# A change to a kernel

A Trainium2 kernel in raw Bass. Each change is traced through the code before it is run; then its result is given, and at the end why.

## The inputs

The reference program's inputs, by name, type and shape:

~~~text
L0_attn_X: float32 [8, 512, 256]
L0_attn_Wq: float32 [256, 1024]
L0_attn_Wk: float32 [256, 256]
L0_attn_Wv: float32 [256, 256]
L0_attn_Wpost: float32 [1024, 256]
L0_ffn_gate_w: float32 [64, 256]
L0_ffn_gate_bias: float32 [64]
L0_ffn_w_gate: float32 [64, 256, 128]
L0_ffn_w_up: float32 [64, 256, 128]
L0_ffn_w_down: float32 [64, 128, 256]
L1_attn_ln_g: float32 [256]
L1_attn_ln_b: float32 [256]
L1_attn_W_in: float32 [1024, 256]
L1_attn_W_x: float32 [96, 512]
L1_attn_W_dt: float32 [512, 64]
L1_attn_b_dt: float32 [512]
L1_attn_W_out: float32 [256, 512]
L1_attn_conv_w: float32 [512, 1, 4]
L1_attn_conv_b: float32 [512]
L1_attn_A_log: float32 [512, 16]
L1_attn_D_param: float32 [512]
L1_attn_alpha: float32 [1]
L1_ffn_W_in: float32 [2040, 256]
L1_ffn_b_in: float32 [2040]
L1_ffn_W_out: float32 [256, 2040]
~~~

## The kernel

This version passes the check below. Parts that the changes do not touch are left out, as marked.

~~~python
import concourse.bass as bass
from concourse import mybir
from contextlib import ExitStack
import itertools
import numpy as np
NB, SEQ, DM = 8, 512, 256
P = 128
TILES = SEQ // P
NT = NB * TILES
KC = DM // P
HEADS, GROUPS, HD = 16, 4, 64
HPG = HEADS // GROUPS
# ... lines 13 to 23 left out
TREES, DEPTH = 8, 7
# ... lines 25 to 34 left out
RING_S_ATT, RING_P, RING_STAT = 3, 4, 4
RING_W = 4
LAG_EXP, LAG_T, LAG_AV, LAG_RAN = 1, 2, 4, 5
PAIRS, PAIR_STEPS = HEADS // 2, 2 * TILES
# ... lines 39 to 54 left out
    def wait_ge(self, sem, value):
        if value > self.seen.get(sem.name, 0):
            self.engine.wait_ge(sem, value)
            self.seen[sem.name] = value
# ... lines 59 to 124 left out
ATT_STEPS = HEADS * TILES
EXP_LN_SET = 6
def in_order(E):
    def attention(b):
# ... lines 129 to 137 left out
        for n in range(ATT_STEPS + LAG_RAN):
# ... lines 139 to 347 left out
    at = [0]
    def beside(b, k, sides, ahead):
        at[0] = k
# ... lines 351 to 429 left out
def build_program(nc, X, Wq, Wk, Wv, Wpost, gateT, gate_bias, w_gate, w_up, w_down, ln_gb, WinT, WxT, WdtT,
# ... lines 431 to 456 left out
    Wk_sb = sb("Wk_sb", [P, KC, GROUPS * 2 * HD])
    Wv_sb = sb("Wv_sb", [P, KC, GROUPS * HD])
# ... lines 459 to 469 left out
    V_sb = sb("V_sb", [P, TILES, GROUPS * HD])
    Pr = sb("Pr", [P, RING_P, SEQ])
    PT = sb("PT", [P, RING_P, TILES, P])
    AT = sb("AT", [P, HEADS // 2, SEQ])
    negmax = sb("negmax", [P, RING_STAT])
    rowsum, rowrec, rowinv = sb("rowsum", [P, 2, PAIR_STEPS]), sb("rowrec", [P, PAIR_STEPS]), sb("rowinv", [P, PAIR_STEPS, HD])
# ... lines 476 to 487 left out
    at = [0]
# ... lines 489 to 525 left out
    masked = [Pr[:, 0, :], Pr[:, 1, :], Pr[:, 2, :], PT[:, 0, :, :].rearrange("p b c -> p (b c)")]
    dec_sb = PT[:, 1, :, :].rearrange("p b c -> p (b c)").bitcast(bf16).rearrange("p (a b) -> p a b", b=SEQ)
# ... lines 528 to 532 left out
    bank = [ctx.enter_context(nc.psum_tensor(f"bank{i}", [P, SEQ], fp32)) for i in range(8)]
    PROBT, AV, SIDE = 3, 4, 5
    PROJ = PROBT
# ... lines 536 to 559 left out
    (att_norm, att_tr, att_xT, att_vmm, att_v, att_kmm, att_qmm, att_k, att_q, att_scored, att_max, att_exp, att_inv,
     att_invmm, att_invbc, att_turned, att_pt, att_av, att_at, att_postmm, att_s) = (sem("att_" + n) for n in (
# ... lines 562 to 616 left out
    def att_place(n):
        return n // PAIR_STEPS, n % PAIR_STEPS // 2, n % 2
    block = ctx.enter_context(nc.Block())
    @block.sync
    def _(sp):
# ... lines 622 to 624 left out
        class Sync(Parts):
# ... lines 626 to 672 left out
            def tree_w(self, b, kind, r):
                place, use = r % RING_W, b * TREES + r
                w.wait_ge(att_scored, ATT_STEPS * attended(b))
                if place >= 2:
                    w.wait_ge(att_av, ATT_STEPS // 2 * attended(b))
# ... lines 678 to 680 left out
                for half in range(2):
                    lo = r * NODES + half * INNER
                    if kind == "in":
                        sp.dma_start(tree_in[place][half], ffn_WinT[:, lo:lo + P].rearrange("(c p) n -> p c n", p=P)).then_inc(tree_in_w[place], 16)
                    else:
                        sp.dma_start(tree_out[place][half], ffn_WoutT[lo:lo + P, :]).then_inc(tree_out_w[place], 16)
# ... lines 687 to 740 left out
    def _(act):
# ... lines 742 to 746 left out
        class Scalar(Parts):
# ... lines 748 to 754 left out
            def first_turn(self, b, c):
                w.wait_ge(first_tr, 2 * b + c + 1)
                w.wait_ge(first_logits, b - 1)
                act.copy(xT_first[b % 2][:, c, :], bank[SIDE][:, :]).then_inc(first_xT, 1)
            def first(self, b):
                w.wait_ge(first_logits, b + 1)
                act.activation(whole(scores[:, b * TILES:(b + 1) * TILES, :]), bank[SIDE][:, 0:TILES * EXPERTS], ACT.Sigmoid).then_inc(first_scores, 1)
            def ssm_weights(self):
                w.wait_ge(route_idx, PARTS)
                for dst, src in ((WinT_sb, WinT), (WxT_sb, WxT), (WoutT_sb, WoutT)):
                    act.dma_start(dst[:, :, :], src.rearrange("(c p) n -> p c n", p=P)).then_inc(w_ssm, 16)
                act.dma_start(WdtT_sb[:, :], WdtT).then_inc(w_ssm, 16)
            def table(self, t):
                t -= LAG_IDS
                if not 0 <= t < NT:
                    return
                hot = one_hot[:, t % RING_H, 1, :].bitcast(bf16)
                ids = [one_hot[:, t % RING_H, 2 + i, :].bitcast(bf16) for i in range(2)]
                w.wait_ge(tab_low, t + 1)
                w.wait_ge(tab_mm, t - RING_H + 1)
                act.activation(ids[0], hot, ACT.Identity, scale=tab_id).then_inc(tab_ids, 1)
                act.activation(ids[1], hot, ACT.Copy, scale=float(t)).then_inc(tab_ids, 1)
            def a_const(self):
                w.wait_ge(w_small, W_SMALL)
                act.activation(A_sb[:, :, :], A_sb[:, :, :], ACT.Exp).then_inc(a_exp, 1)
            def att_ready(self, b, half):
                xa, first = s_sb[:, b % 2], slice(b * TILES, (b + 1) * TILES)
                w.wait_ge(pool_rsqrt, 2 * (stats_first(b) + 1))
                w.wait_ge(x_att[b % 2], 16 * (b // 2 + 1))
                normalise(half, xa, xa, stats0[:, first, 1], stats0[:, first, 2]).then_inc(att_norm, 1)
            def cmb_norm(self, b, half):
                w.wait_ge(pool_rsqrt, 2 * (stats_x1(b) + 1))
                w.wait_ge(tree_tr, 2 * b)
                w.wait_ge(ssm_norm, 2 * b)
                normalise(half, xn1, x1[:, b % 2], lnm[:, b % 2, 1, :], lnm[:, b % 2, 4, :]).then_inc(x1_norm, 1)
            def ssm_norm(self, b, half):
                w.wait_ge(pool_rsqrt, 2 * (stats_ssm(b) + 1))
                w.wait_ge(x1_norm, 2 * (b + 1))
                if b == 0:
                    for i in range(2):
                        w.wait_ge(y_out[i], 16 * EXPERTS // 2)
                else:
                    w.wait_ge(ssm_outmm, TILES * (b - 1))
                normalise(half, z_sb[b % 2], xn1, lnm[:, b % 2, 3, :], lnm[:, b % 2, 5, :]).then_inc(ssm_norm, 1)
            def ssm_pre(self, b):
                w.wait_ge(ssm_gate, gated(b, CB))
                for half in range(2):
                    normalise(half, fin_sb, x1[:, b % 2], lnm[:, b % 2, 1, :], lnm[:, b % 2, 4, :]).then_inc(ssm_pre, 1)
            def att_begin(self, b):
                for c in range(KC):
                    w.wait_ge(att_tr, 2 * b + c + 1)
                    w.wait_ge(att_av, ATT_STEPS // 2 * b)
                    if b >= 2:
                        w.wait_ge(tree_proj, 2 * TREES * (b - 1))
                    act.copy(xaT[:, c, :], bank[2 + c][:, :]).then_inc(att_xT, 1)
            def att_v(self, b, i):
                if i % 2:
                    w.wait_ge(att_vmm, 2 * b + i // 2 + 1)
                    act.copy(V_sb[:, i - 1:i + 1, :].rearrange("p a b -> p (a b)"), bank[2 + i // 2][:, :]).then_inc(att_v, 1)
            def copy_k(self, b, g, bk):
                w.wait_ge(att_kmm, GROUPS * b + g + 1)
                w.wait_ge(att_scored, ATT_STEPS // GROUPS * (GROUPS * b + g - 1))
                act.activation(Kp[:, g % 2, :], bank[bk][:, :], ACT.Copy, scale=HD ** -0.5).then_inc(att_k, 1)
            def copy_q(self, b, p, bk):
                w.wait_ge(att_qmm, PAIRS * b + p + 1)
                w.wait_ge(att_scored, PAIR_STEPS * (PAIRS * b + p - 1))
                act.copy(Qp[:, p % 2, :], bank[bk][:, :]).then_inc(att_q, 1)
            def att_lead(self, b, j):
                if j == 0:
                    self.copy_k(b, 0, K_LEAD)
                else:
                    self.copy_q(b, 0, Q_LEAD)
            def att_step(self, b, n):
                m = n - LAG_EXP
                if 0 <= m < ATT_STEPS:
                    p, i, j = att_place(m)
                    place = b * ATT_STEPS + m
                    w.wait_ge(att_max, place + 1)
                    w.wait_ge(att_turned, place - RING_P + 1 if m >= RING_P else b * ATT_STEPS)
                    if m < RING_P and b >= 2:
                        w.wait_ge(tree_proj, 2 * TREES * (b - 1))
                    act.activation(Pr[:, m % RING_P, :], bank[m % RING_S_ATT][:, :], ACT.Exp, bias=negmax[:, m % RING_STAT:m % RING_STAT + 1],
                                   accum_out=rowsum[:, p % 2, 2 * i + j:2 * i + j + 1]).then_inc(att_exp, 1)
                p, at = n // PAIR_STEPS, n % PAIR_STEPS
                if at == 1 and p >= 1:
# ... lines 840 to 845 stand in the diff
                    act.copy(inv_bc[:, :], bank[PROJ][:, :]).then_inc(att_invbc, 1)
                if at == 4 and p + 1 < PAIRS:
# ... lines 848 to 859 stand in the diff
                    w.wait_ge(exp_wide, n + 1)
                    w.wait_ge(exp_hidden, n - 1)
                    w.wait_ge(weights_out, 16 * PARTS)
                    act.activation(sg[:, n % 2, :], bank[MB][:, 0:CAP], ACT.Tanh, scale=0.5).then_inc(exp_gated, 1)
                n -= LAG_NARROW - LAG_WIDEN
                if 0 <= n < EXPERTS:
                    w.wait_ge(exp_narrow, n + 1)
                    w.wait_ge(y_out[n % 2], 16 * (n // 2))
                    g, own = n // PER_GROUP, n % PER_GROUP
                    w.wait_ge(wy_in[g % 2], 16 * (g // 2 + 1))
                    for h in range(2):
                        ins = act.activation(ye[:, n % 2, h, :], bank[SIDE][:, h * DM:(h + 1) * DM], ACT.Identity, scale=wy[:, g % 2, own, h:h + 1])
                    ins.then_inc(exp_y, 1)
                    w.wait_ge(exp_y, n + 1)
                    act.dma_start(ybuf[n * CAP:(n + 1) * CAP, :].rearrange("(c p) d -> p c d", p=P), ye[:, n % 2, :, :]).then_inc(y_out[n % 2], 16)
            def cmb_silu(self, b):
                for i in range(TILES):
                    w.wait_ge(gathered[i], 16 * TOPK * (b + 1))
                act.activation(whole(acc_sb), whole(acc_sb), ACT.Silu).then_inc(cmb_silu, 1)
            def tree_begin(self, b):
                for c in range(KC):
                    w.wait_ge(tree_tr, 2 * b + c + 1)
                    w.wait_ge(att_postmm, TILES * attended(b))
                    w.wait_ge(tree_turn, 2 * b)
                    act.copy(xT1[:, c, :], bank[c][:, :]).then_inc(tree_xT, 1)
            def tree_b(self, b, r):
                if r >= TREES:
                    return
                for half, m in ((1, P), (0, INNER)):
                    k = 2 * (r % 2) + half
                    w.wait_ge(tree_logit, 2 * (b * TREES + r) + 2 - half)
                    if half == 0:
                        w.wait_ge(tree_dec, b * TREES + r + 1)
                    w.wait_ge(tree_mask, 2 * (b * TREES + r - 2) + half + 1 if r >= 2 else 2 * b * TREES)
                    act.activation(act_sb[0:m, k, :], bank[half][0:m, :], ACT.Silu,
                                   bias=ffn_b_sb[0:m, 2 * r + half:2 * r + half + 1]).then_inc(tree_act, 1)
            def tree_o(self, b):
                w.wait_ge(tree_proj, 2 * TREES * (b + 1))
                for c in range(KC):
                    act.copy(oT[:, c, :], bank[3 + c][:, :]).then_inc(tree_oT, 1)
            def tree_g(self, b):
                for j in range(2):
                    w.wait_ge(tree_turn, 2 * b + j + 1)
                    w.wait_ge(ssm_fin, 3 * TILES * b)
                    act.activation(g1[:, 2 * j:2 * j + 2, :].rearrange("p a b -> p (a b)"), bank[j][:, :], ACT.Silu).then_inc(tree_g1, 1)
            def ssm_scale(self, b, c):
                w.wait_ge(ssm_tr, 2 * b + c + 1)
                w.wait_ge(ssm_resmm, CB * (b - 1))
                act.activation(hT[:, b % 2, c, :], bank[SIDE][:, :], ACT.Identity, scale=ln_gb_sb[:, 0, c:c + 1],
                               bias=ln_gb_sb[:, 1, c:c + 1]).then_inc(ssm_h, 1)
            def ssm_tap(self, b, cb):
                w.wait_ge(ssm_in, CB * b + cb + 1)
                act.activation(xy[:, b % 2, cb, :], bank[SIDE][:, :], ACT.Identity, scale=chan_sb[:, cb, DCONV - 1:DCONV],
                               bias=chan_sb[:, cb, DCONV:DCONV + 1]).then_inc(ssm_tap, 1)
            def ssm_tanh(self, b, cb):
                w.wait_ge(ssm_conv, (DCONV - 1) * (CB * b + cb + 1))
                w.wait_ge(ssm_xs, CB * b + cb - 1)
                w.wait_ge(ssm_fin, 3 * TILES * (b - 1))
                act.activation(res_sb[:, cb % 2, :], xy[:, b % 2, cb, :], ACT.Tanh, scale=0.5).then_inc(ssm_tanh, 1)
            def ssm_half(self, b):
                w.wait_ge(ssm_xdmm, b + 1)
                w.wait_ge(ssm_dtmm, CB * b)
                w.wait_ge(bc_out, 16 * b)
                act.activation(xd[0:DTR + 2 * DS, :], bank[SIDE][0:DTR + 2 * DS, :], ACT.Copy, scale=SILU_HALF).then_inc(ssm_xd, 1)
            def ssm_abs(self, b, cb):
                w.wait_ge(ssm_dtmm, CB * b + cb + 1)
                w.wait_ge(ssm_input, scanned(b, cb))
                act.activation(u_sb[:, size_slot(b, cb), :], bank[SIDE][:, :], ACT.Abs, bias=chan_sb[:, cb, DCONV + 1:DCONV + 2]).then_inc(ssm_abs, 1)
                w.wait_ge(ssm_decay, scanned(b, cb))
                act.activation(dt_sb[:, size_slot(b, cb), :], bank[SIDE][:, :], ACT.Identity, bias=chan_sb[:, cb, DCONV + 1:DCONV + 2]).then_inc(ssm_raw, 1)
            def ssm_soft(self, b, part):
                places = [whole(u_sb[:, own, :]) for own, _ in size_runs(b, part)]
                w.wait_ge(ssm_abs, CB * b + sum(SIZE_PARTS[part]))
                for u in places:
                    ins = act.activation(u, u, ACT.Exp, scale=-1.0)
                ins.then_inc(ssm_soft, 1)
                w.wait_ge(ssm_soft, 2 * (len(SIZE_PARTS) * b + part) + 1)
                if part == 0:
                    act.add_instruction(mybir.InstLoadActFuncSet(name=nc.get_next_instruction_name(), engine=act.engine, act_func_set_id=EXP_LN_SET))
                for u in places:
# ... lines 940 to 976 left out
    def _(dve):
# ... lines 978 to 1008 left out
        class Vector(Parts):
# ... lines 1010 to 1029 left out
            def att_step(self, b, n):
                m = n - LAG_EXP
                if 0 <= m < ATT_STEPS:
                    w.wait_ge(att_scored, b * ATT_STEPS + m + 1)
                    dve.tensor_reduce(negmax[:, m % RING_STAT:m % RING_STAT + 1], bank[m % RING_S_ATT][:, :], AX.X, ALU.max, negate=True).then_inc(att_max, 1)
                p, at = n // PAIR_STEPS - 1, n % PAIR_STEPS
                if p < 0:
                    return
                use = PAIRS * b + p
                if at == 1:
                    w.wait_ge(att_exp, PAIR_STEPS * (use + 1))
                    w.wait_ge(att_inv, use)
                    dve.reciprocal(rowrec[:, :], rowsum[:, p % 2, :]).then_inc(att_rec, 1)
                if at == LAG_AV:
                    w.wait_ge(att_av, TILES * (use + 1))
                    w.wait_ge(att_invbc, use + 1)
# ... lines 1046 to 1261 left out
            def tree_b(self, b, r):
                if r < TREES:
                    w.wait_ge(tree_logit, 2 * (b * TREES + r) + 2)
                    w.wait_ge(tree_path, 2 * (b * TREES + r - 1) if r >= 2 else 2 * b * TREES)
                    w.wait_ge(att_av, ATT_STEPS // 2 * attended(b))
# ... lines 1267 to 1270 left out
            def mask(self, b, r, half):
# ... lines 1272 to 1275 left out
                w.wait_ge(att_turned, ATT_STEPS * attended(b))
                w.wait_ge(att_av, ATT_STEPS // 2 * attended(b))
# ... lines 1278 to 1397 left out
                pool.dma_start(x1[:, b % 2, own, :], X[b].rearrange("(t p) d -> p t d", p=P)[:, own, :], accum_op=ALU.add).then_inc(x_cmb[b % 2], 16)
            def cmb_rsqrt(self, b):
                rsqrt(stats_x1(b), *(lnm[:, b % 2, i, :] for i in (0, 1, 4)))
            def ssm_rsqrt(self, b):
                rsqrt(stats_ssm(b), *(lnm[:, b % 2, i, :] for i in (2, 3, 5)))
            def ssm_step(self, g):
                if g < NB * SCAN:
                    b, cb, _, load = ssm_place(g)
                    w.wait_ge(ssm_u, len(SIZE_PARTS) * b + PART_OF[cb] + 1)
                    w.wait_ge(b_in[load % RING_BC], 16 * (load // RING_BC + 1))
                    if g >= RING_S:
                        w.wait_ge(*summed(g - RING_S))
                    pool.tensor_tensor(st_sb[:, g % RING_S, :], u_sb[:, size_slot(b, cb), :], B_sb[:, load % RING_BC, :], ALU.mult).then_inc(ssm_input, 1)
                m = g - LAG_C
                if 0 <= m < NB * SCAN and c_by_pool(m):
                    v, load = st_sb[:, m % RING_S, :], ssm_place(m)[3]
                    w.wait_ge(ssm_scan, m + 1)
                    w.wait_ge(c_in[load % RING_BC], 16 * (load // RING_BC + 1))
                    pool.tensor_tensor(v, v, C_sb[:, load % RING_BC, :], ALU.mult).then_inc(ssm_c_pool, 1)
                m = g - LAG_SUM
                if 0 <= m < NB * SCAN and m % PAIR_CB == PAIR_CB - 1:
                    b, cb, _, _ = ssm_place(m)
                    first = (m - PAIR_CB + 1) % RING_S
                    w.wait_ge(ssm_c_pool, c_pool_before(m + 1))
                    w.wait_ge(ssm_c_dve, c_dve_before(m + 1))
                    w.wait_ge(ssm_base, CB * b + cb + 1)
                    if m >= CB:
                        w.wait_ge(*summed(m - CB))
                    pool.dma_start(whole(xy[:, b % 2, cb - PAIR_CB + 1:cb + 1, :]), whole(st_sb[:, first:first + PAIR_CB, :]),
                                   accum_op=ALU.add).then_inc(ssm_sum[cb // PAIR_CB], 16)
        in_order(Pool())
    @block.tensor
    def _(pe):
        w = Gate(pe)
        def turn(src, banks, done):
            w.wait_ge(pool_const, 2)
            for c in range(KC):
                for i in range(TILES):
                    ins = pe.transpose(bank[banks[c]][:, i * P:(i + 1) * P], src[:, i, c * P:(c + 1) * P], ident[:, :])
                ins.then_inc(done, 1)
        class Tensor(Parts):
            def first_turn(self, b, c):
                w.wait_ge(pool_const, 2)
                w.wait_ge(first_norm, b + 1)
                w.wait_ge(first_scores, b)
                w.wait_ge(first_xT, 2 * b + c)
                for i in range(TILES):
                    ins = pe.transpose(bank[SIDE][:, i * P:(i + 1) * P], xn_all[:, b * TILES + i, c * P:(c + 1) * P], ident[:, :])
                ins.then_inc(first_tr, 1)
            def first(self, b):
                w.wait_ge(first_xT, 2 * (b + 1))
                w.wait_ge(w_first, W_FIRST)
                for i in range(TILES):
                    for c in range(KC):
                        ins = pe.matmul(bank[SIDE][:, i * EXPERTS:(i + 1) * EXPERTS], xT_first[b % 2][:, c, i * P:(i + 1) * P], gw_sb[:, c, :],
                                        start=(c == 0), stop=(c == KC - 1))
                ins.then_inc(first_logits, 1)
            def att_begin(self, b):
                w.wait_ge(att_norm, 2 * (b + 1))
                w.wait_ge(att_s, TILES * b)
                w.wait_ge(pool_const, 2)
                for c in range(KC):
                    if b >= 2:
                        w.wait_ge(*((tree_oT, 2 * (b - 2) + 1) if c else (tree_mask, 2 * TREES * (b - 1))))
                    for i in range(TILES):
                        ins = pe.transpose(bank[2 + c][:, i * P:(i + 1) * P], s_sb[:, b % 2, i, c * P:(c + 1) * P], ident[:, :])
                    ins.then_inc(att_tr, 1)
            def att_v(self, b, i):
                bk = 2 + i // 2
                w.wait_ge(att_xT, 2 * (b + 1))
                w.wait_ge(w_att, W_ATT)
                for c in range(KC):
                    ins = pe.matmul(bank[bk][:, (i % 2) * DM:(i % 2 + 1) * DM], xaT[:, c, i * P:(i + 1) * P], Wv_sb[:, c, :],
                                    start=(c == 0), stop=(c == KC - 1))
                if i % 2:
                    ins.then_inc(att_vmm, 1)
            def product(self, weight, bk):
                for c in range(KC):
                    ins = pe.matmul(bank[bk][:, :], weight[:, c, :], xaT[:, c, :], start=(c == 0), stop=(c == KC - 1))
                return ins
# ... lines 1478 to 1489 stand in the diff
                w.wait_ge(att_exp, b * ATT_STEPS)
                if b >= 2:
                    w.wait_ge(tree_g1, 2 * (b - 1))
                if j == 0:
                    self.product(Wk_sb[:, :, 0:P], K_LEAD).then_inc(att_kmm, 1)
                else:
                    self.product(Wq_sb[:, :, 0:P], Q_LEAD).then_inc(att_qmm, 1)
            def score(self, b, n):
                for m in (n, n + 1):
                    p, i, j = att_place(m)
                    if m >= RING_S_ATT:
                        w.wait_ge(att_exp, b * ATT_STEPS + m - RING_S_ATT + 1)
                    else:
                        w.wait_ge(att_v, 2 * b + 1 if m < 2 else 2 * (b + 1))
                        w.wait_ge(att_exp, b * ATT_STEPS)
                        if b >= 2:
                            w.wait_ge(tree_g1, 2 * (b - 1))
                    w.wait_ge(att_q, PAIRS * b + p + 1)
                    w.wait_ge(att_k, GROUPS * b + p // 2 + 1)
                    own = slice(j * HD, (j + 1) * HD)
                    pe.matmul(bank[m % RING_S_ATT][:, :], Qp[own, p % 2, i * P:(i + 1) * P], Kp[own, p // 2 % 2, :], start=True, stop=True).then_inc(att_scored, 1)
            def turn_p(self, b, m):
                p, at = (m + LAG_T) // PAIR_STEPS, (m + LAG_T) % PAIR_STEPS
# ... lines 1513 to 1521 stand in the diff
            def values(self, b, m, chunks):
                p, i, _ = att_place(m)
                w.wait_ge(att_pt, b * ATT_STEPS + m + 2)
                w.wait_ge(att_at, PAIRS * b + p)
                if b >= 2:
                    w.wait_ge(tree_oT, 2 * (b - 1))
                g = p // 2
                for c in chunks:
                    for j in range(2):
                        ins = pe.matmul(bank[AV][j * HD:(j + 1) * HD, i * P:(i + 1) * P], V_sb[:, c, g * HD:(g + 1) * HD], PT[:, (m + j) % RING_P, c, :],
                                        start=(c == 0), stop=(c == TILES - 1))
                if c == TILES - 1:
                    ins.then_inc(att_av, 1)
            def spread(self, b, p):
# ... lines 1536 to 1547 stand in the diff
                    if self.other(b, p, at) and 0 <= n - LAG_AV < ATT_STEPS:
# ... lines 1549 to 1556 stand in the diff
                if at == 2 and p >= 1:
                    self.spread(b, p - 1)
                if at == 4 and p + 1 < PAIRS:
                    self.product_q(b, p + 1)
                if at == 6 and p + 1 < PAIRS and p % 2:
                    self.product_k(b, (p + 1) // 2)
                return self.has_other(p, at)
            def att_post(self, b, i):
                bk = 2 + i % 2
                w.wait_ge(att_at, HEADS // 2 * (b + 1))
                w.wait_ge(att_exp, ATT_STEPS * (b + 1))
                w.wait_ge(att_invbc, PAIRS * (b + 1))
                w.wait_ge(att_s, TILES * b + i - 1)
                for p in range(HEADS // 2):
                    ins = pe.matmul(bank[bk][:, 0:DM], AT[:, p, i * P:(i + 1) * P], Wpost_sb[:, p, :], start=(p == 0), stop=(p == HEADS // 2 - 1))
                ins.then_inc(att_postmm, 1)
            def route(self, part, j):
                if j != 5:
                    return
                sel_b = RT[4][:, part * ROUTE_TILES:(part + 1) * ROUTE_TILES, :].rearrange("p a b -> p (a b)")[:, 0:ROUTE_TILES * EXPERTS // 2].bitcast(bf16)
                w.wait_ge(route_sel, part + 1)
                w.wait_ge(dve_tri, 1)
                w.wait_ge(pool_const, 4)
                w.wait_ge(route_copied, 2 * part)
                for i, weight in enumerate((tri_sb, ones_sb)):
                    pe.matmul(bank[6 + i][:, :], weight[:, :], sel_b, start=True, stop=True).then_inc(route_pos, 1)
            def table(self, t):
                t -= LAG_SLOTS
                if t < 0:
                    return
                high = one_hot[:, t % RING_H, 0, :].bitcast(bf16)
                ids = one_hot[:, t % RING_H, 2:4, :].rearrange("p a b -> p (a b)").bitcast(bf16).rearrange("p (k e) -> p k e", k=2)
                w.wait_ge(route_copied, 2 * PARTS)
                w.wait_ge(tab_high, t + 1)
                w.wait_ge(tab_ids, 2 * (t + 1))
                pair = 2 * LOW
                for q in range(EXPERTS // 2):
                    g, j = q // 4, q % 4
                    ins = pe.matmul(bank[MA][j * pair:(j + 1) * pair, g * 2 * pair:(g + 1) * 2 * pair], high[:, q * pair:(q + 1) * pair],
                                    ids[:, :, q * pair:(q + 1) * pair], start=(t == 0 and g == 0), stop=(t == NT - 1),
                                    tile_position=(0, j * pair), skip_group_check=True)
                ins.then_inc(tab_mm, 1)
            def exp_step(self, n):
                if n < EXPERTS:
                    r = n % RING_X
                    w.wait_ge(xe_in[r], 32 * (n // RING_X + 1))
                    w.wait_ge(tab_step, 1)
                    w.wait_ge(exp_xT, n)
                    for c in range(KC):
                        for s in range(2):
                            ins = pe.transpose(bank[MA][:, c * CAP + s * P:c * CAP + (s + 1) * P], xe[:, r, s, c * P:(c + 1) * P], ident[:, :])
                    ins.then_inc(exp_turn, 1)
                n -= LAG_WIDEN
                if 0 <= n < EXPERTS:
                    r = n % RING_E
                    g, own = n // PER_GROUP, n % PER_GROUP
                    w.wait_ge(exp_xT, PER_GROUP * (g + 1))
                    w.wait_ge(route_copied, 2 * PARTS)
                    w.wait_ge(we_in[r], 48 * (n // RING_E + 1))
                    w.wait_ge(exp_hidden, n)
                    for j in range(2):
                        weight = we[:, r, j, :].rearrange("p (c i) -> p c i", c=KC)
                        for c in range(KC):
                            ins = pe.matmul(bank[MB][:, j * CAP:(j + 1) * CAP], weight[:, c, :], xeT[:, g % 2, c, own * CAP:(own + 1) * CAP], start=(c == 0), stop=(c == KC - 1))
                    ins.then_inc(exp_wide, 1)
                n -= LAG_NARROW - LAG_WIDEN
                if 0 <= n < EXPERTS:
                    r = n % RING_E
                    w.wait_ge(exp_hidden, n + 1)
                    w.wait_ge(first_scores, NB)
                    w.wait_ge(exp_y, n)
                    for s in range(2):
                        ins = pe.matmul(bank[SIDE][:, s * DM:(s + 1) * DM], he[:, n % 2, s * P:(s + 1) * P], we[:, r, 2, :], start=True, stop=True)
                    ins.then_inc(exp_narrow, 1)
            def tree_begin(self, b):
                w.wait_ge(x1_norm, 2 * (b + 1))
                w.wait_ge(att_exp, ATT_STEPS * attended(b))
                w.wait_ge(tree_g1, 2 * b)
                turn(xn1, (0, 1), tree_tr)
            def logits(self, b, r, half):
# ... lines 1637 to 1639 left out
                w.wait_ge(att_exp, ATT_STEPS * attended(b))
# ... lines 1641 to 1737 left out
def host_layout(d):
# ... lines 1739 to 1756 left out
    before = np.tril(np.ones((EG, EG), f), -1)
    place = np.arange(P)
    table_const = np.zeros((P, 2 * LOW + 3 + PER_GROUP), f)
    table_const[:, 0:LOW], table_const[:, LOW:2 * LOW] = np.arange(LOW), LOW * np.arange(HIGH)
    table_const[:, 2 * LOW] = place + 1
    table_const[place, 2 * LOW + 1 + place // HIGH % 2] = 1.0
    table_const[place, 2 * LOW + 3 + place // HIGH] = 1.0
# ... lines 1764 to 1784 left out
~~~

## The check

Each version is built for the chip and then run in the instruction-level simulator with its race detector on. The run must end, and the outputs must be finite and agree with the reference within bounds. A version can fail by a data race, a semaphore race, a deadlock, NaN or inf, wrong values, a read of memory that it has not written, or a refusal by the build. The simulator fills memory that was never written with NaN and refuses most reads of bytes that still belong to an earlier tile.

## Change 1, to the kernel above

~~~diff
--- before.py
+++ after.py
@@ -840,6 +840,12 @@
                     w.wait_ge(att_rec, PAIRS * b + p)
                     w.wait_ge(att_invmm, PAIRS * b + p - 1)
                     act.copy(rowinv[:, :, :], wide(rowrec[:, :], [[1, PAIR_STEPS], [0, HD]])).then_inc(att_inv, 1)
+                m = n - LAG_T
+                if 0 <= m < ATT_STEPS:
+                    place = b * ATT_STEPS + m
+                    w.wait_ge(att_turned, place + 1)
+                    w.wait_ge(att_av, (place - RING_P) // 2 + 1 if m >= RING_P else b * ATT_STEPS // 2)
+                    act.copy(PT[:, m % RING_P, :, :].rearrange("p a b -> p (a b)"), bank[PROBT][:, :]).then_inc(att_pt, 1)
                 if at == 2 and p >= 1:
                     w.wait_ge(att_invmm, PAIRS * b + p)
                     w.wait_ge(att_at, PAIRS * b + p - 1)
@@ -848,12 +854,6 @@
                     self.copy_q(b, p + 1, PROJ)
                 if at == 6 and p + 1 < PAIRS and p % 2:
                     self.copy_k(b, (p + 1) // 2, PROJ)
-                m = n - LAG_T
-                if 0 <= m < ATT_STEPS:
-                    place = b * ATT_STEPS + m
-                    w.wait_ge(att_turned, place + 1)
-                    w.wait_ge(att_av, (place - RING_P) // 2 + 1 if m >= RING_P else b * ATT_STEPS // 2)
-                    act.copy(PT[:, m % RING_P, :, :].rearrange("p a b -> p (a b)"), bank[PROBT][:, :]).then_inc(att_pt, 1)
             def exp_step(self, n):
                 n -= LAG_WIDEN
                 if 0 <= n < EXPERTS:
@@ -1478,12 +1478,12 @@
             def product_k(self, b, g):
                 w.wait_ge(att_q, PAIRS * b + 2 * g + 1)
                 w.wait_ge(att_invbc, PAIRS * b + 2 * g - 1)
-                w.wait_ge(att_pt, b * ATT_STEPS + PAIR_STEPS * (2 * g - 1) + 6 - LAG_T)
+                w.wait_ge(att_pt, b * ATT_STEPS + PAIR_STEPS * (2 * g - 1) + 7 - LAG_T)
                 self.product(Wk_sb[:, :, g * P:(g + 1) * P], PROJ).then_inc(att_kmm, 1)
             def product_q(self, b, p):
                 w.wait_ge(att_k, GROUPS * b + p // 2 + p % 2)
                 w.wait_ge(att_invbc, PAIRS * b + p - 1)
-                w.wait_ge(att_pt, b * ATT_STEPS + PAIR_STEPS * (p - 1) + 4 - LAG_T)
+                w.wait_ge(att_pt, b * ATT_STEPS + PAIR_STEPS * (p - 1) + 5 - LAG_T)
                 self.product(Wq_sb[:, :, p * P:(p + 1) * P], PROJ).then_inc(att_qmm, 1)
             def att_lead(self, b, j):
                 w.wait_ge(att_xT, 2 * (b + 1))
@@ -1513,9 +1513,9 @@
                 w.wait_ge(att_exp, b * ATT_STEPS + m + 1)
                 w.wait_ge(att_pt, b * ATT_STEPS + m)
                 w.wait_ge(att_v, 2 * (b + 1))
-                w.wait_ge(att_q, PAIRS * b + min(p + 1 + (at >= 4), PAIRS))
-                w.wait_ge(att_k, GROUPS * b + min(p + (at >= 6), PAIRS - 1) // 2 + 1)
-                w.wait_ge(att_invbc, PAIRS * b + (p - (at < 2) if p else 0))
+                w.wait_ge(att_q, PAIRS * b + min(p + 1 + (at > 4), PAIRS))
+                w.wait_ge(att_k, GROUPS * b + min(p + (at > 6), PAIRS - 1) // 2 + 1)
+                w.wait_ge(att_invbc, PAIRS * b + (p - (at <= 2) if p else 0))
                 for c in range(TILES):
                     ins = pe.transpose(bank[PROBT][:, c * P:(c + 1) * P], Pr[:, m % RING_P, c * P:(c + 1) * P], ident[:, :])
                 ins.then_inc(att_turned, 1)
@@ -1536,12 +1536,14 @@
                 w.wait_ge(att_inv, PAIRS * b + p + 1)
                 w.wait_ge(att_q, PAIRS * b + min(p + 2, PAIRS))
                 w.wait_ge(att_k, GROUPS * b + min(p + 1, PAIRS - 1) // 2 + 1)
-                w.wait_ge(att_pt, b * ATT_STEPS + PAIR_STEPS * (p + 1) + 2 - LAG_T)
+                w.wait_ge(att_pt, b * ATT_STEPS + PAIR_STEPS * (p + 1) + 3 - LAG_T)
                 for i in range(TILES):
                     ins = pe.transpose(bank[PROJ][:, i * P:(i + 1) * P], whole(rowinv[:, 2 * i:2 * i + 2, :]), ident[:, :])
                 ins.then_inc(att_invmm, 1)
             def att_step(self, b, n):
                 p, at = n // PAIR_STEPS, n % PAIR_STEPS
+                if 0 <= n - LAG_T < ATT_STEPS:
+                    self.turn_p(b, n - LAG_T)
                 if n % 2 == 0:
                     if n < ATT_STEPS:
                         self.score(b, n)
@@ -1549,8 +1551,6 @@
                         self.values(b, n - LAG_AV, (0, 1))
                 elif 0 <= n - 1 - LAG_AV < ATT_STEPS:
                     self.values(b, n - 1 - LAG_AV, (2, 3) if self.has_other(p, at - 1) else (0, 1, 2, 3))
-                if 0 <= n - LAG_T < ATT_STEPS:
-                    self.turn_p(b, n - LAG_T)
             def has_other(self, p, at):
                 return at == 2 and p >= 1 or at == 4 and p + 1 < PAIRS or at == 6 and p + 1 < PAIRS and p % 2 == 1
             def other(self, b, p, at):
~~~

### Trace

1. The diff, in order.
- ACT `att_step`: the `PT` copy (bank `PROBT`, `att_turned`, `att_av`, `att_pt`) moves ahead of the `inv_bc`, `copy_q` and `copy_k` work.
- PE `product_k` and `product_q`: the `att_pt` threshold rises by 1.
- PE `turn_p`: `at >= 4`, `at >= 6`, `at < 2` become `at > 4`, `at > 6`, `at <= 2`.
- PE `spread`: the `att_pt` threshold goes from `+ 2 - LAG_T` to `+ 3 - LAG_T`.
- PE `att_step`: `turn_p` moves from last to first.

2. Constants: `PROJ = PROBT = 3`, `PAIR_STEPS = 8`, `ATT_STEPS = 64`, `PAIRS = 8`, `LAG_T = 2`, `LAG_AV = 4`. The loop `range(ATT_STEPS + LAG_RAN)` gives n = 0..68. The PT copy runs for m = n-2 in 0..63, thus n = 2..65, with 64 increments of `att_pt` per block.

3. ACT move: can the copy at step n wait for PE work that sits behind ACT's own later work? It needs `att_turned` ≥ 64b+n-1, from `turn_p(n-2)`, now first in PE step n. That needs `att_exp` ≥ 64b+n-1, given by exp(n-2) in ACT step n-1, and `att_pt` ≥ 64b+n-2, from the previous copy. At n=12 (p=1, at=4), `att_q` must reach 8b+2, which step 4 supplied. Copying q(2) comes later on both sides. The two orders match.

4. `product_q` at n=4 is called with p=1 and waits for `att_pt` ≥ 64b+0+5-2 = 3 past the base. That is copy m=2, which belongs to n=4 and now precedes `copy_q` on ACT. At n=52 (p=7): 48+3=51, copy m=50. Its last call is p=7, since `p + 1 < PAIRS`, so no overrun. Bank 3 is drained before the product writes it.

5. `product_k` at n=14 is called with g=1: `att_pt` ≥ 8+7-2 = 13, copy m=12 at n=14. The last, g=3 at n=46: 40+5=45, copy m=44. This closes.

6. `turn_p` guards: may a transpose overwrite bank 3 while a projection is still unread? At n=5, at=5 requires `att_q` ≥ 8b+2, the q(1) copy of step 4. At at=7 with p odd, `att_k` must include the step 6 copy. At n=11 (p=1, at=3), `att_invbc` ≥ 8b+1, the step 10 copy. At at=2 only p-1 is asked, right because `spread` now follows. At the tail n=65 (p=8, at=1): `att_q` is clamped to 8b+8, `att_k` to 4b+4, and `att_invbc` asks 8b+7, all supplied by n=58. This closes.

7. `score` after `turn_p`: score(n) needs exp up to n-2, the same exp that `turn_p(n-2)` needs, so the added delay forms no cycle. `values(n-4)` needs `att_pt` ≥ 64b+n-2, copy m=n-3 from step n-1. PT reuse: copy m=6 at n=8 waits `att_av` for values of m=2, issued by PE step 7. This closes.

8. `spread`: a normal call at n=10 has p=0 and waits for 64b + 8 + 3 - 2 = 64b+9, copy m=8, run at ACT n=10 before `inv_bc`. Correct.
Does the last call also have such a copy? At n=66, p=8 and at=2. `if at == 2 and p >= 1` holds, with no upper bound on p, giving `spread(b, 7)`. The call through `if self.other(b, p, at)` sits under `n % 2 == 0`, outside `if n < ATT_STEPS`. Its wait is 64b + 8·8 + 3 - 2 = 64b+65. For b=0 that is 65.
The copy at n=66 would be m=64, which fails `m < ATT_STEPS`. After m=63 (n=65) the semaphore stands at 64. The old line asked exactly 64. The neighbouring waits use `min(p + 2, PAIRS)` and `min(p + 1, PAIRS - 1)`, but this one has no clamp.

9. Could the 65th increment come from block 1? Its first copy needs `att_turned` ≥ 65, posted by a transpose that PE issues after the stuck wait in its own in-order stream. PE stays at `spread(0, 7)`. ACT at n=66 waits for `att_invmm` ≥ 8, which only that spread posts. The printed code has one incrementer of `att_pt`, the ACT copy. The cycle does not open.

10. Weighing: bank 3 exclusion holds in the steady state, so no race or wrong value precedes this. The certain fault, on every schedule, is in the first attention block: PE waits for `att_pt` ≥ 65 while only 64 can arrive. The forecast is a hang at the tail of block 0.

Verdict before the run: it deadlocks (chance of passing: 3 in 100).

### Result

The version deadlocked.

~~~text
DeadlockException: Deadlock detected!
simulate(): machine quiescent with 29 timeline(s) still parked — deadlock:
  Core 0: PE waits for ACT, ACT waits for PE.
  Core 0: PE is stuck at I-19284 (Matmult, kernel.py:1541): att_pt (Sem138) is 64 and must be >= 65. ACT I-2012 (TensorCopy, kernel.py:848) would add 1, but comes 66 instructions after I-1919, where ACT is stuck; 447 more instructions would add to it.
  Core 0: ACT is stuck at I-1919 (EventSemaphore, just before kernel.py:852): att_invmm (Sem135) is 7 and must be >= 8. PE I-19287 (Matmult, kernel.py:1541) would add 1, but c
~~~

## Trying a fix

Step 8 found it, with step 9. PE at line 1541, inside `spread(0, 7)`, has `att_pt` at 64 and must see 65; ACT, just before line 852, has `att_invmm` at 7 and needs 8. The message is cut after that. The repair caps the threshold at the block's `ATT_STEPS` copies.

~~~diff
--- before.py
+++ after.py
@@ -1537,5 +1537,5 @@
                 w.wait_ge(att_q, PAIRS * b + min(p + 2, PAIRS))
                 w.wait_ge(att_k, GROUPS * b + min(p + 1, PAIRS - 1) // 2 + 1)
-                w.wait_ge(att_pt, b * ATT_STEPS + PAIR_STEPS * (p + 1) + 3 - LAG_T)
+                w.wait_ge(att_pt, b * ATT_STEPS + min(PAIR_STEPS * (p + 1) + 3 - LAG_T, ATT_STEPS))
                 for i in range(TILES):
                     ins = pe.transpose(bank[PROJ][:, i * P:(i + 1) * P], whole(rowinv[:, 2 * i:2 * i + 2, :]), ident[:, :])
~~~

For p = 0 to 6 the threshold is unchanged, at most 57 past the base. For p = 7 it becomes 64, the copy of m = 63, which drains the last transpose from bank 3. PE then posts `att_invmm` and ACT proceeds. `product_q` and `product_k` stop at 51 and 45, so neither needs a cap. The remaining risk is a fault in later blocks or in left-out lines that this early deadlock hid. Chance of passing: 92 in 100.

The patched version passed the check.

The pass confirms that the cap in `spread` removes the deadlock and that no second fault lay behind it under this check; the patched version was not run on a chip. It cures the fault: 64 still means that every copy of block 0 has read bank 3, and no order is added. The earlier `PT` copy and `turn_p` stay, and the printed lines show no other threshold to cap.

## Why change 1 failed

The deciding rule is arithmetic from the code: a threshold must not exceed the increments that can arrive before the wait is passed. Before the change `+ 2 - LAG_T` met the block's total exactly at the last `spread`, so the line needed no clamp. A chip would hang too (not run); the Trainium skill's "Debugging Trainium Hangs" names unsatisfiable semaphore waits as a usual cause.

The trace in hindsight. The forecast was right, with the right cause. Step 8 decided it by evaluating the tail call, and step 9 closed the escape through block 1 and named the ACT wait; both hold. The body of the attention loop is partly left out, so that both engines reach n = 66 rested on the printed `range(ATT_STEPS + LAG_RAN)`; the two stuck instructions confirm it. Step 10's claim that bank 3 exclusion holds in the steady state agrees with the pass of the patched version.

To carry over. When a software pipeline's stage moves earlier and the wait thresholds on its semaphore are raised to match, evaluate each raised threshold at the last call, in the drain steps where the producer's range guard has already stopped the increments. Neighbouring waits clamped with `min` are a hint to check the one that is not; only its value at the last call decides.
